# A change to a kernel

A Trainium2 kernel in raw Bass. Each change is traced through the code before it is run; then its result is given, and at the end why.

## The inputs

From the reference program:

~~~python
kernel_name = 'mk_dlrm_tower_d1_rec_r8_4ed4d6'
~~~

The reference program's inputs, by name, type and shape:

~~~text
r_dense_features: float32 [2048, 128]
ids: int32 [2048, 26]
tbl_0: float32 [12500, 128]
tbl_1: float32 [1000, 128]
tbl_2: float32 [1250, 128]
tbl_3: float32 [1000, 128]
tbl_4: float32 [1000, 128]
tbl_5: float32 [1000, 128]
tbl_6: float32 [1000, 128]
tbl_7: float32 [12500, 128]
tbl_8: float32 [12500, 128]
tbl_9: float32 [125000, 128]
tbl_10: float32 [1000, 128]
tbl_11: float32 [1250, 128]
tbl_12: float32 [1000, 128]
tbl_13: float32 [12500, 128]
tbl_14: float32 [1000, 128]
tbl_15: float32 [1250, 128]
tbl_16: float32 [1000, 128]
tbl_17: float32 [1000, 128]
tbl_18: float32 [12500, 128]
tbl_19: float32 [12500, 128]
tbl_20: float32 [1000, 128]
tbl_21: float32 [12500, 128]
tbl_22: float32 [12500, 128]
tbl_23: float32 [1000, 128]
tbl_24: float32 [1250, 128]
tbl_25: float32 [1000, 128]
W_top1: float32 [607, 512]
b_top1: float32 [512]
W_top2: float32 [512, 256]
b_top2: float32 [256]
W_top3: float32 [256, 1]
~~~

## The kernel

This version passes the check below. Lines that stand in the diff are not repeated here, as marked.

~~~python
from contextlib import ExitStack
from itertools import accumulate
import concourse.bass as bass
from concourse import mybir
# ... lines 5 to 11 stand in the diff
COLUMNS = GATHERED + ONE_HOT
CH = 256
NCH = B // CH
TILES = CH // 128
GROUPS = CH // 4
FW = F + 1
KT = 8
KP = ROWS // KT
SPLIT = KP // 16 * 16
# ... lines 21 to 37 stand in the diff
TR_SLOTS = TILES * TR_HALF
PAIRS = (NO + 1) // 2
# ... lines 40 to 79 stand in the diff
    return i % ROW_RING, landed
def wait(eng, sem, value):
    if value > 0:
        eng.wait_ge(sem, value)
def dlrm_tower(nc, dense_t, ids_gather, ids_one_hot, tables, w1_dense, w1_z, w2, b2, w3, out):
    f32, f32r, i32 = mybir.dt.float32, mybir.dt.float32r, mybir.dt.int32
    ALU, ACT = mybir.AluOpType, mybir.ActivationFunctionType
    ctx = ExitStack()
    with ctx:
        def sb(name, shape, dt=f32):
            return ctx.enter_context(nc.sbuf_tensor(name, shape, dt))
        def banks(name, n):
            return [ctx.enter_context(nc.psum_tensor(f"{name}{i}", [128, 512], f32)) for i in range(n)]
        def sem(name):
            return ctx.enter_context(nc.semaphore(name))
        ident = sb("ident", [128, 128])
        first_row = sb("first_row", [128, 1])
        table_hi = sb("table_hi", [128, NO, KT, D], f32r)
        table_lo = sb("table_lo", [128, NO, KT, D], f32r)
        idx = sb("idx", [128, NCH * TILES * NG], i32)
        rows = sb("rows", [128, ROW_RING, TR_TABLES, D])
        idb = sb("idb", [128, ID_RING, 2, CH], i32)
        one_hot = sb("one_hot", [128, OH_RING, CH], f32r)
# ... lines 103 to 141 stand in the diff
        oh_used = sem("oh_used")
        t_done = sem("t_done")
        et_copied = sem("et_copied")
# ... lines 145 to 153 stand in the diff
        h1_hi_done = sem("h1_hi_done")
        h1_split = sem("h1_split")
        h2_sums = sem("h2_sums")
        h2_done = sem("h2_done")
        y_sums = sem("y_sums")
        y_copied = sem("y_copied")
        y_out = sem("y_out")
        waits_apart = sem("waits_apart")
        block = ctx.enter_context(nc.Block())
        def apart(eng):
            eng.sem_inc(waits_apart, 1)
        def et_tile(tile):
# ... lines 166 to 181 stand in the diff
                c, i = divmod(pair, PAIRS)
                before, half = divmod(pair - ID_RING, PAIRS)
                wait(sp, oh_ready, (before * NO + min(2 * half + 2, NO)) * KT)
                n = min(2, NO - 2 * i)
                src = ids_one_hot[c:c + 1, 2 * i:2 * i + n, :]
                sp.dma_start(idb[:, pair % ID_RING, 0:n, :], src.broadcast_to([128, n, CH]))\
                    .then_inc(idb_in[pair % ID_RING], 16)
            def load_dense(c):
                wait(sp, xt_copied, c - 1)
                wait(sp, x_split, c - 1)
                sp.dma_start(xt[c % 2][:, :], dense_t[:, c * CH:(c + 1) * CH]).then_inc(xt_in[c % 2], 16)
            first = TILES * NG
            sp.dma_start(idx[:, 0:first], ids_gather[:, 0:first]).then_inc(idx_in[0], 16)
            load_ids(0)
            for n, f in enumerate(ONE_HOT):
                if n >= STAGES:
                    sp.wait_ge(table_lo_done, n - STAGES + 1)
                src = tables[f].rearrange("(p k) d -> p k d", k=KT)
                sp.dma_start(table[n][0:SPLIT], src[0:SPLIT]).then_inc(table_in[n], 16)
# ... lines 201 to 226 stand in the diff
            nc.gpsimd.iota(first_row[:, :], [[0, 1]], base=0, channel_multiplier=KT,
                           allow_small_or_imprecise_dtypes=True).then_inc(consts, 1)
            pool.wait_ge(consts, 2)
            nc.gpsimd.affine_select(out=ident[:, :], in_=ident[:, :], compare_op=ALU.not_equal, fill=1.0,
                                    base=0, pattern=[[-1, 128]], channel_multiplier=1).then_inc(consts, 1)
            pool.wait_ge(idx_in[0], 16)
            for i in range(NCH * TR_SLOTS):
                if i == TR_SLOTS:
                    pool.wait_ge(idx_in[1], 16)
                wait(pool, t_done, i - ROW_RING + 1)
                apart(pool)
                tile, j = divmod(i, TR_HALF)
                for n in range(SIZES[j]):
                    k = FIELD_AT[j] + n
                    nc.gpsimd.indirect_dma_start(
# ... lines 242 to 247 stand in the diff
                act.wait_ge(table_in[n], 32)
                nc.scalar.copy(table_hi[0:KP, n], table[n][0:KP]).then_inc(table_hi_done, 1)
            for n in range(STAGES):
                table_hi_part(n)
            for kind, c, n in PLAN:
                if kind == "O" and n == 0:
                    wait(act, g_done, (c - 1) * G_BANKS + G_BANKS // 2)
                    if c == 1:
                        act.wait_ge(table_lo_done, NO)
# ... lines 257 to 269 stand in the diff
                    last.then_inc(et_copied, 1)
                if kind == "O" and c == 0 and n + STAGES < NO:
                    table_hi_part(n + STAGES)
# ... lines 273 to 279 stand in the diff
                    bank = n // 2
# ... lines 281 to 303 stand in the diff
                        nc.scalar.activation(h1_parts[0][:, 2 * half:2 * half + 2, :],
                                             m_ps[half][:, :].rearrange("p (m b) -> p m b", m=2), ACT.Relu)\
                            .then_inc(h1_hi_done, 1)
                if kind == "M":
                    act.wait_ge(h2_sums, c + 1)
                    wait(act, y_out, c * 16)
                    for m in range(2):
                        last = nc.scalar.activation(h2[:, m, :], m_ps[0][:, m * CH:(m + 1) * CH], ACT.Relu,
                                                    bias=b2s[:, m:m + 1])
                    last.then_inc(h2_done, 1)
                if kind == "Y":
                    act.wait_ge(y_sums, c + 1)
                    nc.scalar.copy(y, m_ps[1][0:1, 0:CH]).then_inc(y_copied, 1)
                    act.wait_ge(y_copied, c + 1)
                    act.dma_start(out[:, c * CH:(c + 1) * CH], y).then_inc(y_out, 16)
            act.wait_ge(y_out, NCH * 16)
        @block.vector
        def _(dve):
            for bank in g_ps:
                nc.vector.memset(bank[:, 0:G_GROUPS * F], 0.0).then_inc(g_cleared, 1)
            def split_parts(parts, src, hi_done, count, done):
                hi, lo = parts
                nc.vector.tensor_copy(hi, src).then_inc(hi_done, 1)
                dve.wait_ge(hi_done, count)
                nc.vector.tensor_tensor(lo, src, hi.bitcast(f32), ALU.subtract).then_inc(done, 1)
            def table_lo_part(n):
                dve.wait_ge(table_hi_done, n + 1)
                nc.vector.tensor_tensor(table_lo[0:KP, n], table[n][0:KP], table_hi[0:KP, n].bitcast(f32),
                                        ALU.subtract).then_inc(table_lo_done, 1)
            def build(unit):
                c, n = divmod(unit, NO)
                pair = c * PAIRS + n // 2
                if n % 2 == 0:
                    dve.wait_ge(idb_in[pair % ID_RING], (pair // ID_RING + 1) * 16)
                for k in range(KT):
                    at = unit * KT + k
                    wait(dve, oh_used, at - OH_RING + 1)
                    nc.vector.tensor_scalar(one_hot[0:KP, at % OH_RING, :], idb[0:KP, pair % ID_RING, n % 2, :],
                                            first_row[0:KP, 0:1], float(k), ALU.subtract, ALU.is_equal)\
# ... lines 343 to 384 stand in the diff
                        hi, lo = [t[:, 2 * half:2 * half + 2, :] for t in h1_parts]
                        nc.vector.scalar_tensor_tensor(lo, m_ps[half][:, :].rearrange("p (m b) -> p m b", m=2), 0.0,
                                                       hi.bitcast(f32), ALU.max, ALU.subtract).then_inc(h1_split, 1)
# ... lines 388 to 396 stand in the diff
                        rhs = zt_parts[b][:, k - 1, :] if k else x_parts[b][:, :]
                        last = nc.tensor.matmul(m_ps[m // 2][:, m % 2 * CH:(m % 2 + 1) * CH],
                                                w1_parts[a][:, k, m * 128:(m + 1) * 128], rhs,
                                                start=k == m % 2 == 0 and (a, b) == (0, 0),
                                                stop=k == KZ and m % 2 == 1 and (a, b) == (0, 1))
# ... lines 402 to 418 stand in the diff
                        for part in (table_hi, table_lo):
                            last = nc.tensor.matmul(ps[:, n % 2 * CH:(n % 2 + 1) * CH], part[0:KP, n, k, :],
                                                    one_hot[0:KP, at % OH_RING, :], start=k == 0 and part is table_hi,
                                                    stop=k == KT - 1 and part is table_lo)
                        last.then_inc(oh_used, 1)
                if kind == "G":
                    bank = n // 2
                    if c == 0 and n == 0:
                        pe.wait_ge(g_cleared, 2)
                    if n % (G_STEPS // 2) == 0:
                        slot = (n // (G_STEPS // 2) + 1) * TR_HALF - 1
                        pe.wait_ge(et_copied, max(EMPTIED["T", c, slot], EMPTIED["O", c, (NO - 1) // 2 * 2]) + 1)
                        pe.wait_ge(xt_copied, c + 1)
                    if n % 2 == 0:
                        wait(pe, g_copied, c * G_BANKS + bank - 1)
                    e = et_tile(TILES * c + n // (G_STEPS // 2))
# ... lines 435 to 468 stand in the diff
                    pe.wait_ge(x_split, c + 1)
                    wait(pe, h1_split, 2 * c)
# ... lines 471 to 477 stand in the diff
                        for k in range(4):
                            if m == 0 and k == 0:
                                pe.wait_ge(h1_split, 2 * c + 1)
                            if m == 0 and k == 2:
                                pe.wait_ge(h1_split, 2 * c + 2)
                            for a, b in ((0, 0), (1, 0), (0, 1)):
                                last = nc.tensor.matmul(m_ps[0][:, m * CH:(m + 1) * CH],
                                                        w2_parts[a][:, k, m * 128:(m + 1) * 128],
                                                        h1_parts[b][:, k, :],
                                                        start=k == 0 and (a, b) == (0, 0),
                                                        stop=k == 3 and (a, b) == (0, 1))
                    last.then_inc(h2_sums, 1)
                if kind == "Y":
                    pe.wait_ge(h2_done, c + 1)
                    for k in range(H2 // 128):
                        last = nc.tensor.matmul(m_ps[1][0:1, 0:CH], w3s[:, k:k + 1], h2[:, k, :],
                                                start=k == 0, stop=k == H2 // 128 - 1)
                    last.then_inc(y_sums, 1)
def kernel(**inputs):
    import numpy as np
    import concourse.bacc as bacc
    from concourse.bass_utils import run_bass_kernel_spmd
    nc = bacc.Bacc("TRN2", target_bir_lowering=False, num_devices=1)
    arrays = {}
    def give(name, a):
        a = np.ascontiguousarray(a)
# ... lines 504 to 516 stand in the diff
        give("ids_one_hot", one_hot),
        [give(f"tbl_{f}_in", np.asarray(inputs[f"tbl_{f}"])) for f in range(F)],
        give("w1_dense", np.concatenate([w1[:D], w1[D + F + NPAIR:]])),
        give("w1_z", w1_z),
        give("w2", np.asarray(inputs["W_top2"])),
        give("b2", np.asarray(inputs["b_top2"]).reshape(H2 // 128, 128).T),
        give("w3", np.asarray(inputs["W_top3"]).reshape(H2 // 128, 128).T),
    ]
    out = nc.dram_tensor("out", (1, B), mybir.dt.float32, kind="ExternalOutput").ap()
    dlrm_tower(nc, *args, out)
    r = run_bass_kernel_spmd(nc, [arrays], core_ids=[0])
    return r.results[0]["out"].reshape(B, 1)
~~~

## The check

Each version is built for the chip and then run in the instruction-level simulator with its race detector on. The run must end, and the outputs must be finite and agree with the reference within bounds. A version can fail by a data race, a semaphore race, a deadlock, NaN or inf, wrong values, a read of memory that it has not written, or a refusal by the build. The simulator fills memory that was never written with NaN and refuses most reads of bytes that still belong to an earlier tile.

## Change 1, to the kernel above

~~~diff
--- before.py
+++ after.py
@@ -5,7 +5,7 @@
 B, F, D = 2048, 26, 128
 H1, H2 = 512, 256
 NPAIR = F * (F - 1) // 2
-ONE_HOT = (1, 3, 4, 5, 6, 10, 12, 14, 16)
+ONE_HOT = (1, 3, 4, 5, 6, 10, 12, 14, 16, 17)
 ROWS = 1000
 GATHERED = tuple(f for f in range(F) if f not in ONE_HOT)
 NO, NG = len(ONE_HOT), len(GATHERED)
@@ -21,17 +21,18 @@
 TILE_W = 128 * FW
 ET_TILES = 3
 PHASE = [(step[0], int(step[1:])) for step in (
-    "T0 G4 G5 O5 T1 G6 G7 X0 O6 T2 A0 A1 O7 T3 A2 A3 O8 Z0 Z1 K0 T4 Z2 K1 "
-    "T5 G0 G1 K2 T6 G2 G3 T7 O0 T8 O1 M0 O2 T9 O3 Y0 O4").split()]
+    "T0 O5 G4 G5 O6 G6 G7 T1 X0 O7 D0 D1 O8 T2 Z0 D2 K0 O9 T3 D3 D4 D5 Z1 K1 G0 G1 T4 D6 O0 G2 G3 D7 O1 T5 D8 "
+    "O2 Z2 T6 K2 O3 T7 O4 M0 Y0").split()]
 AHEAD = 5
+LAST_SP, LAST_ACT, LAST_POOL = (0, 1), (2,), (3,)
 G_STEPS = 8
 def later(kind, n):
     if kind == "O" and n < AHEAD:
         return 1
-    return -1 if kind in "AZXKMY" or kind == "G" and n >= G_STEPS // 2 else 0
-PLAN = [(kind, p + later(kind, n), n) for p in range(-1, NCH + 1) for kind, n in PHASE
+    return -1 if kind in "DZXKMY" or kind == "G" and n >= G_STEPS // 2 else 0
+PLAN = [(kind, p + later(kind, n), n) for p in range(-1, NCH + 2) for kind, n in PHASE
         if 0 <= p + later(kind, n) < NCH]
-SIZES = (4, 4, 3, 3, 3)
+SIZES = (4, 4, 4, 4)
 FIELD_AT = list(accumulate(SIZES, initial=0))
 TR_TABLES = max(SIZES)
 TR_HALF = len(SIZES)
@@ -40,40 +41,36 @@
 G_BANKS = 4
 G_GROUPS = GROUPS // G_BANKS
 ID_RING = 2
-OH_RING = 16
+OH_RING = 12
 ROW_RING = 6
-STAGES = 4
+STAGES = 5
 def ends_pair(n):
     return n % 2 == 1 or n == NO - 1
 STARTED = [x for x in PLAN if x[0] == "T" or x[0] == "O" and x[2] % 2 == 0]
 SLOT = {x: i for i, x in enumerate(STARTED)}
 EMPTIED = {(kind, c, n - n % 2 if kind == "O" else n): i for i, (kind, c, n) in enumerate(
     x for x in PLAN if x[0] == "T" or x[0] == "O" and ends_pair(x[2]))}
-A_BANKS = -(-F // 8)
-PACKS = [(i // 8, (i, i + 2), i // 4 * 4 + 1 + i % 2) for i in range(F - 2) if i % 4 < 2] + \
-    [(A_BANKS - 1, (i,), i + 1) for i in (F - 2, F - 1)]
-PACK_AT = list(accumulate([len(cols) * (FW - f) for _, cols, f in PACKS], initial=0))
-KZ = -(-PACK_AT[-1] // 128)
+BLOCKS = ((6, 4, 0, 0), (14, 4, 0, 80), (10, 4, 1, 0), (0, 2, 1, 64), (22, 2, 1, 116), (24, 2, 1, 124),
+          (2, 2, 2, 0), (4, 2, 2, 48), (18, 4, 2, 92))
+KZ = 3
 ZW = KZ * 128
-A_USES = A_BANKS + KZ
-W_LOADS = 16 * (KZ + 5)
-W_READY = 3 + 2 * (1 + KZ)
+W_READY = 1 + 2 * (KZ + 2)
+BIAS_ROW = ZW - 1
+QUARTERS = 4
+ET_BANKS = 4
+LANDED = [16 * QUARTERS * sum(block[2] == part for block in BLOCKS) for part in range(KZ)]
 def z_inputs():
-    rows = []
-    for _, cols, f in PACKS:
-        for i in cols:
-            for j in range(f, FW):
+    rows = [-1] * ZW
+    for i0, n, part, at in BLOCKS:
+        for j in range(i0 + 1, FW):
+            for i in range(i0, i0 + n):
+                r = part * 128 + at + (j - i0 - 1) * n + i - i0
                 if j == F:
-                    rows.append(D + COLUMNS[i])
+                    rows[r] = D + COLUMNS[i]
                 elif j > i:
                     a, b = sorted((COLUMNS[i], COLUMNS[j]))
-                    rows.append(D + F + a * (F - 1) - a * (a - 1) // 2 + b - a - 1)
-                else:
-                    rows.append(-1)
-    return rows + [-1] * (ZW - len(rows))
-def a_use(c, i):
-    use = c * A_USES + i
-    return use % 2, use // 2 + 1
+                    rows[r] = D + F + a * (F - 1) - a * (a - 1) // 2 + b - a - 1
+    return rows
 def rows_use(c, n):
     i = c * TR_SLOTS + n
     landed = sum(16 * SIZES[j % TR_HALF] for j in range(i % ROW_RING, i + 1, ROW_RING))
@@ -103,39 +100,40 @@
         xt = [sb(f"xt{i}", [128, CH]) for i in range(2)]
         et = sb("et", [128, ET_TILES * TILE_W])
         gram = sb("gram", [128, GROUPS * F])
-        spare = et[:, (ET_TILES - 1) * TILE_W:]
-        staging = [spare[:, n * KT * D:(n + 1) * KT * D] for n in range(STAGES - 1)] + [gram[:, 0:KT * D]]
-        table = [staging[n % STAGES].rearrange("p (k d) -> p k d", k=KT) for n in range(NO)]
-        raw = [n for n in range(NO) if n % STAGES < STAGES - 1]
-        w2_raw = staging[raw[-2] % STAGES]
-        w1_late = staging[raw[-1] % STAGES]
-        w1_again = w1_late[:, 0:H1]
-        z = sb("z", [128, 4, ZW])
+        zt_raw = sb("zt_raw", [128, KZ, CH])
         x_parts = [sb(f"x_{part}", [128, CH], f32r) for part in ("hi", "lo")]
         zt_parts = [sb(f"zt_{part}", [128, KZ, CH], f32r) for part in ("hi", "lo")]
         h1_parts = [sb(f"h1_{part}", [128, H1 // 128, CH], f32r) for part in ("hi", "lo")]
         h2 = sb("h2", [128, H2 // 128, CH])
         y = h2[0:1, 0, :]
+        spare = et[:, (ET_TILES - 1) * TILE_W:]
+        raw = sb("raw", [128, 1024])
+        W = KT * D
+        staging = [spare[:, 0:W], spare[:, W:2 * W], spare[:, 2 * W:3 * W], gram[:, 0:W]] + \
+            [raw[:, i * W:(i + 1) * W] for i in range(STAGES - 4)]
+        table = [staging[n % STAGES].rearrange("p (k d) -> p k d", k=KT) for n in range(NO)]
+        flat_h2, flat_z = [t[:, :, :].rearrange("p a b -> p (a b)") for t in (h2, zt_raw)]
+        w1_raw = [flat_h2, flat_z[:, 0:H1], raw[:, 0:H1], spare[:, W:W + H1]]
+        w1_again = raw[:, H1:2 * H1]
+        w2_raw = spare[:, 0:W]
         w1_parts = [sb(f"w1_{part}", [128, 1 + KZ, H1], f32r) for part in ("hi", "lo")]
-        flat_z = z[:, :, :].rearrange("p a b -> p (a b)")
-        w1_raw = [flat_z[:, i * H1:(i + 1) * H1] for i in range(KZ)] + [w1_late[:, H1:2 * H1]]
         w2_parts = [sb(f"w2_{part}", [128, H1 // 128, H2], f32r) for part in ("hi", "lo")]
         w3s = sb("w3s", [128, H2 // 128])
         b2s = sb("b2s", [128, H2 // 128])
-        et_ps = banks("et_ps", 2)
+        et_ps = banks("et_ps", ET_BANKS)
         g_ps = banks("g_ps", 2)
-        a_ps = banks("a_ps", 2)
         m_ps = banks("m_ps", 2)
         idx_in = [sem(f"idx_in{i}") for i in range(2)]
         idb_in = [sem(f"idb_in{i}") for i in range(ID_RING)]
         table_in = [sem(f"table_in{n}") for n in range(NO)]
         xt_in = [sem(f"xt_in{i}") for i in range(2)]
-        w_in = sem("w_in")
+        w_in = [sem(f"w_in{i}") for i in range(KZ + 3)]
         consts = sem("consts")
         table_hi_done = sem("table_hi_done")
         table_lo_done = sem("table_lo_done")
         w_ready = sem("w_ready")
-        z_cleared = sem("z_cleared")
+        one_set = sem("one_set")
+        z_in = [sem(f"z_in{n}") for n in range(KZ)]
         g_cleared = sem("g_cleared")
         rows_in = [sem(f"rows_in{j}") for j in range(ROW_RING)]
         oh_ready = sem("oh_ready")
@@ -145,9 +143,8 @@
         xt_copied = sem("xt_copied")
         g_done = sem("g_done")
         g_copied = sem("g_copied")
-        a_done = sem("a_done")
-        a_free = [sem(f"a_free{i}") for i in range(2)]
         zt_hi_done = sem("zt_hi_done")
+        zt_split = sem("zt_split")
         x_hi_done = sem("x_hi_done")
         x_split = sem("x_split")
         h1_sums = sem("h1_sums")
@@ -166,16 +163,16 @@
             return et[:, tile % ET_TILES * TILE_W:(tile % ET_TILES + 1) * TILE_W]
         def et_fields(tile, f, n):
             return et_tile(tile).rearrange("d (b f) -> d f b", f=FW)[:, f:f + n, :]
-        def z_pieces(n, a_bank):
-            for at, (bank, cols, f) in zip(PACK_AT, PACKS):
-                if bank == n:
-                    half = cols[0] % 2 * GROUPS
-                    i = cols[0] % 8 // 2
-                    dst = z[0:GROUPS, :, at:at + len(cols) * (FW - f)]
-                    src = a_bank[half:half + GROUPS, :].rearrange("g (i q f) -> g i q f", i=4, q=4)
-                    yield dst.rearrange("g q (i f) -> g i q f", i=len(cols)), src[:, i:i + len(cols), :, f:FW]
-        def by_act(c, n):
-            return c == NCH - 1 and n % 2 == 1
+        def move_block(eng, c, n, quarters):
+            i0, width, part, at = BLOCKS[n]
+            for q in quarters:
+                src = gram[32 * q + i0 + 1:32 * q + FW, i0 * GROUPS:(i0 + width) * GROUPS]
+                dst = zt_raw[at:at + width * (F - i0), part, q * GROUPS:(q + 1) * GROUPS]
+                eng.dma_start(dst, src.rearrange("j (i g) -> j i g", i=width)).then_inc(z_in[part], 16)
+        def await_gram(eng, c):
+            eng.wait_ge(g_copied, (c + 1) * G_BANKS)
+            eng.wait_ge(one_set, 1)
+            wait(eng, zt_split, c * KZ)
         @block.sync
         def _(sp):
             def load_ids(pair):
@@ -201,26 +198,33 @@
                 sp.dma_start(table[n][SPLIT:KP], src[SPLIT:KP]).then_inc(table_in[n], 16)
                 if n == 1:
                     load_ids(1)
-                if n == 2:
+                if n == 4:
                     load_dense(0)
-                if n >= STAGES and n % 2 == 1:
-                    load_ids(n // 2)
+                if n >= STAGES - 1:
+                    load_ids(n - STAGES + 3)
+            loaded = NO - STAGES + 3
             sp.dma_start(idx[:, first:], ids_gather[:, first:]).then_inc(idx_in[1], 16)
             load_dense(1)
+            sp.wait_ge(table_lo_done, 7)
+            sp.dma_start(w1_raw[0], w1_dense[0:D, :]).then_inc(w_in[0], 16)
+            sp.dma_start(w1_again, w1_dense[D:, :]).then_inc(w_in[0], 16)
             for k in range(KZ):
-                src = w1_z[(k - 1) * 128:k * 128, :] if k else w1_dense[0:D, :]
-                sp.dma_start(w1_raw[k], src).then_inc(w_in, 16)
-            sp.dma_start(b2s[:, :], b2).then_inc(w_in, 16)
-            sp.dma_start(w3s[:, :], w3).then_inc(w_in, 16)
-            sp.wait_ge(table_lo_done, NO)
+                sp.dma_start(w1_raw[1 + k], w1_z[k * 128:(k + 1) * 128, :]).then_inc(w_in[1 + k], 16)
             sp.dma_start(w2_raw.rearrange("p (k n) -> p k n", n=H2), w2.rearrange("(k p) n -> p k n", p=128))\
-                .then_inc(w_in, 16)
-            sp.dma_start(w1_again, w1_dense[D:, :]).then_inc(w_in, 16)
-            sp.dma_start(w1_raw[KZ], w1_z[(KZ - 1) * 128:, :]).then_inc(w_in, 16)
-            for pair in range(NO // 2, NCH * PAIRS):
-                load_ids(pair)
-                if pair % PAIRS == 0 and pair // PAIRS >= 2:
-                    load_dense(pair // PAIRS)
+                .then_inc(w_in[KZ + 1], 16)
+            sp.dma_start(b2s[:, :], b2).then_inc(w_in[KZ + 2], 16)
+            sp.dma_start(w3s[:, :], w3).then_inc(w_in[KZ + 2], 16)
+            for kind, c, n in PLAN:
+                if kind == "O" and ends_pair(n):
+                    pair = c * PAIRS + n // 2 + ID_RING
+                    if loaded <= pair < NCH * PAIRS:
+                        load_ids(pair)
+                        if pair % PAIRS == 0 and pair // PAIRS >= 2:
+                            load_dense(pair // PAIRS)
+                if kind == "D":
+                    if n == 0:
+                        await_gram(sp, c)
+                    move_block(sp, c, n, range(QUARTERS) if c < NCH - 1 else LAST_SP)
         @block.gpsimd
         def _(pool):
             nc.gpsimd.memset(ident[:, :], 0.0).then_inc(consts, 1)
@@ -242,6 +246,10 @@
                         out=rows[:, i % ROW_RING, n, :], out_offset=None, in_=tables[GATHERED[k]],
                         in_offset=bass.IndirectOffsetOnAxis(idx[:, tile * NG + k:tile * NG + k + 1], 0))\
                         .then_inc(rows_in[i % ROW_RING], 16)
+            if LAST_POOL:
+                await_gram(pool, NCH - 1)
+                for n in range(len(BLOCKS)):
+                    move_block(pool, NCH - 1, n, LAST_POOL)
         @block.scalar
         def _(act):
             def table_hi_part(n):
@@ -257,13 +265,13 @@
                         act.wait_ge(w_ready, W_READY)
                     act.wait_ge(xt_in[c % 2], (c // 2 + 1) * 16)
                     for t in range(TILES):
-                        last = nc.scalar.copy(et_fields(TILES * c + t, F, 1)[:, 0, :],
-                                              xt[c % 2][:, t * 128:(t + 1) * 128])
+                        last = nc.scalar.copy(et_fields(TILES * c + t, F, 1)[:, 0, :].rearrange("d (q g) -> d q g", q=4),
+                                              xt[c % 2][:, :].rearrange("d (q t g) -> d t q g", q=4, t=TILES)[:, t])
                     last.then_inc(xt_copied, 1)
                 if kind == "O" and ends_pair(n):
                     act.wait_ge(oh_used, (c * NO + n + 1) * KT)
                     held = n % 2 + 1
-                    src = et_ps[SLOT["O", c, n - n % 2] % 2][:, 0:held * CH]\
+                    src = et_ps[SLOT["O", c, n - n % 2] % ET_BANKS][:, 0:held * CH]\
                         .rearrange("d (f t b) -> d t f b", f=held, t=TILES)
                     for t in range(TILES):
                         last = nc.scalar.copy(et_fields(TILES * c + t, NG + n - n % 2, held), src[:, t])
@@ -273,7 +281,7 @@
                 if kind == "T":
                     act.wait_ge(t_done, c * TR_SLOTS + n + 1)
                     tile, j = divmod(c * TR_SLOTS + n, TR_HALF)
-                    src = et_ps[SLOT["T", c, n] % 2][:, 0:SIZES[j] * 128]
+                    src = et_ps[SLOT["T", c, n] % ET_BANKS][:, 0:SIZES[j] * 128]
                     nc.scalar.copy(et_fields(tile, FIELD_AT[j], SIZES[j]),
                                    src.rearrange("d (f b) -> d f b", f=SIZES[j])).then_inc(et_copied, 1)
                 if kind == "G" and n % 2 == 1:
@@ -281,23 +289,26 @@
                     act.wait_ge(g_done, c * G_BANKS + bank + 1)
                     if c == 0 and n == 1:
                         act.wait_ge(table_lo_done, NO)
+                    if c > 0 and n == 1:
+                        for part in range(KZ):
+                            act.wait_ge(z_in[part], c * LANDED[part])
                     dst = gram[:, :].rearrange("p (f g) -> p g f", f=F)[:, bank * G_GROUPS:(bank + 1) * G_GROUPS, :]
                     src = g_ps[bank % 2][:, 0:G_GROUPS * F].rearrange("p (g f) -> p g f", f=F)
                     nc.scalar.copy(dst, src).then_inc(g_copied, 1)
-                if kind == "A" and by_act(c, n):
-                    bank, use = a_use(c, n)
-                    act.wait_ge(a_done, c * A_USES + n + 1)
-                    for dst, src in z_pieces(n, a_ps[bank]):
-                        last = nc.scalar.copy(dst, src)
-                    last.then_inc(a_free[bank], 1)
+                if kind == "D" and c == NCH - 1 and LAST_ACT:
+                    if n == 0:
+                        await_gram(act, c)
+                    move_block(act, c, n, LAST_ACT)
                 if kind == "Z":
-                    act.wait_ge(a_done, c * A_USES + A_BANKS + n + 1)
-                    src = a_ps[a_use(c, A_BANKS + n)[0]][:, 0:CH].rearrange("z (q g) -> z q g", q=4)
-                    nc.scalar.copy(zt_parts[0][:, n, :].rearrange("z (g q) -> z q g", q=4), src)\
-                        .then_inc(zt_hi_done, 1)
+                    act.wait_ge(z_in[n], (c + 1) * LANDED[n])
+                    if c == 0:
+                        act.wait_ge(w_ready, W_READY)
+                    wait(act, h1_sums, 2 * c)
+                    nc.scalar.copy(zt_parts[0][:, n, :], zt_raw[:, n, :]).then_inc(zt_hi_done, 1)
                 if kind == "K" and n == KZ - 1:
                     if c == 0:
-                        act.wait_ge(w_in, W_LOADS)
+                        act.wait_ge(w_ready, W_READY)
+                        act.wait_ge(w_in[KZ + 2], 32)
                     wait(act, h2_sums, c)
                     for half in range(2):
                         act.wait_ge(h1_sums, 2 * c + half + 1)
@@ -343,42 +354,36 @@
                         .then_inc(oh_ready, 1)
                 if unit + 1 < NO:
                     table_lo_part(unit + 1)
-            def split_weights():
-                dve.wait_ge(w_in, W_LOADS)
-                split_parts([t[:, :, :] for t in w2_parts], w2_raw.rearrange("p (k n) -> p k n", n=H2),
-                            w_ready, 1, w_ready)
-                nc.vector.tensor_tensor(w1_raw[0], w1_raw[0], w1_again, ALU.add).then_inc(w_ready, 1)
-                dve.wait_ge(w_ready, 3)
-                for k in range(1 + KZ):
-                    split_parts([t[:, k, :] for t in w1_parts], w1_raw[k], w_ready, 2 * k + 4, w_ready)
-                dve.wait_ge(w_ready, W_READY)
-                nc.vector.memset(z[0:GROUPS, :, PACK_AT[-1]:ZW], 0.0).then_inc(z_cleared, 1)
-                dve.wait_ge(z_cleared, 1)
-                nc.vector.memset(z[0:GROUPS, :, PACK_AT[-1]:PACK_AT[-1] + 1], 1.0).then_inc(z_cleared, 1)
+            def split_weights(k):
+                if k == 0:
+                    dve.wait_ge(w_in[0], 32)
+                    nc.vector.tensor_tensor(w1_raw[0], w1_raw[0], w1_again, ALU.add).then_inc(w_ready, 1)
+                    dve.wait_ge(w_ready, 1)
+                else:
+                    dve.wait_ge(w_in[k], 16)
+                if k <= KZ:
+                    split_parts([t[:, k, :] for t in w1_parts], w1_raw[k], w_ready, 2 * k + 2, w_ready)
+                else:
+                    split_parts([t[:, :, :] for t in w2_parts], w2_raw.rearrange("p (k n) -> p k n", n=H2),
+                                w_ready, 2 * k + 2, w_ready)
+            nc.vector.memset(zt_raw[96:128, KZ - 1, :], 1.0).then_inc(one_set, 1)
             dve.wait_ge(consts, 3)
             table_lo_part(0)
             build(0)
             for kind, c, n in PLAN:
                 if kind == "O" and c * NO + n + 1 < NCH * NO:
                     build(c * NO + n + 1)
-                if kind == "G" and c == 0 and n == G_STEPS // 2 - 1:
-                    split_weights()
-                if kind == "G" and n == G_STEPS // 2:
+                if kind == "G" and c == 0 and n < 4:
+                    for k in ((0, 1), (2,), (3,), (4,))[n]:
+                        split_weights(k)
+                if kind == "G" and n == 7:
                     wait(dve, h1_sums, 2 * c)
                     dve.wait_ge(xt_in[c % 2], (c // 2 + 1) * 16)
                     split_parts([t[:, :] for t in x_parts], xt[c % 2][:, :], x_hi_done, c + 1, x_split)
-                if kind == "A" and not by_act(c, n):
-                    bank, use = a_use(c, n)
-                    dve.wait_ge(a_done, c * A_USES + n + 1)
-                    for dst, src in z_pieces(n, a_ps[bank]):
-                        last = nc.vector.tensor_copy(dst, src)
-                    last.then_inc(a_free[bank], 1)
                 if kind == "Z":
-                    bank, use = a_use(c, A_BANKS + n)
                     dve.wait_ge(zt_hi_done, c * KZ + n + 1)
-                    hi, lo = [t[:, n, :].rearrange("z (g q) -> z q g", q=4) for t in zt_parts]
-                    nc.vector.tensor_tensor(lo, a_ps[bank][:, 0:CH].rearrange("z (q g) -> z q g", q=4),
-                                            hi.bitcast(f32), ALU.subtract).then_inc(a_free[bank], 1)
+                    nc.vector.tensor_tensor(zt_parts[1][:, n, :], zt_raw[:, n, :], zt_parts[0][:, n, :].bitcast(f32),
+                                            ALU.subtract).then_inc(zt_split, 1)
                 if kind == "K" and n == KZ - 1:
                     for half in range(2):
                         dve.wait_ge(h1_hi_done, 2 * c + half + 1)
@@ -388,9 +393,6 @@
         @block.tensor
         def _(pe):
             pe.wait_ge(consts, 3)
-            def wait_a(c, i):
-                bank, use = a_use(c, i)
-                pe.wait_ge(a_free[bank], use)
             def first_layer(c, k):
                 for m in range(4):
                     for a, b in ((0, 0), (1, 0), (0, 1)):
@@ -402,17 +404,17 @@
                     if k == KZ and m % 2 == 1:
                         last.then_inc(h1_sums, 1)
             for kind, c, n in PLAN:
-                if (kind == "T" or kind == "O" and n % 2 == 0) and SLOT[kind, c, n] >= 2:
-                    pe.wait_ge(et_copied, EMPTIED[STARTED[SLOT[kind, c, n] - 2]] + 1)
+                if (kind == "T" or kind == "O" and n % 2 == 0) and SLOT[kind, c, n] >= ET_BANKS:
+                    pe.wait_ge(et_copied, EMPTIED[STARTED[SLOT[kind, c, n] - ET_BANKS]] + 1)
                 if kind == "T":
                     place, landed = rows_use(c, n)
-                    ps = et_ps[SLOT["T", c, n] % 2]
+                    ps = et_ps[SLOT["T", c, n] % ET_BANKS]
                     pe.wait_ge(rows_in[place], landed)
                     for k in range(SIZES[n % TR_HALF]):
                         last = nc.tensor.transpose(ps[:, k * 128:(k + 1) * 128], rows[:, place, k, :], ident[:, :])
                     last.then_inc(t_done, 1)
                 if kind == "O":
-                    ps = et_ps[SLOT["O", c, n - n % 2] % 2]
+                    ps = et_ps[SLOT["O", c, n - n % 2] % ET_BANKS]
                     for k in range(KT):
                         at = (c * NO + n) * KT + k
                         pe.wait_ge(oh_ready, at + 1)
@@ -435,34 +437,11 @@
                     for i in range(GROUPS // G_STEPS):
                         grp = n * GROUPS // G_STEPS + i
                         for q in range(4):
-                            at, col = (4 * grp + q) % 128 * FW, grp % G_GROUPS * F
+                            at, col = (32 * q + grp % 32) * FW, grp % G_GROUPS * F
                             last = nc.tensor.matmul(g_ps[bank % 2][32 * q:32 * q + FW, col:col + F], e[:, at:at + FW],
                                                     e[:, at:at + F], start=True, stop=True)
                     if n % 2 == 1:
                         last.then_inc(g_done, 1)
-                if kind == "A":
-                    if n == 0:
-                        pe.wait_ge(g_copied, (c + 1) * G_BANKS)
-                    if c * A_USES + n >= 2:
-                        wait_a(c, n - 2)
-                    a_bank = a_ps[a_use(c, n)[0]]
-                    apart(pe)
-                    for i in range(8 * n, min(8 * n + 8, F), 2):
-                        last = nc.tensor.transpose(a_bank[:, i % 8 * 64:i % 8 * 64 + 128],
-                                                   gram[:, i * GROUPS:(i + 2) * GROUPS], ident[:, :])
-                    last.then_inc(a_done, 1)
-                if kind == "Z":
-                    pe.wait_ge(z_cleared, 2)
-                    if n == 0:
-                        wait_a(c, A_BANKS - 1)
-                    wait_a(c, A_BANKS + n - 2)
-                    apart(pe)
-                    a_bank = a_ps[a_use(c, A_BANKS + n)[0]]
-                    for q in range(4):
-                        last = nc.tensor.transpose(a_bank[:, q * GROUPS:(q + 1) * GROUPS],
-                                                   z[0:GROUPS, q, n * 128:(n + 1) * 128],
-                                                   ident[0:GROUPS, 0:GROUPS])
-                    last.then_inc(a_done, 1)
                 if kind == "X":
                     if c == 0:
                         pe.wait_ge(w_ready, W_READY)
@@ -471,7 +450,7 @@
                     wait(pe, y_copied, c)
                     first_layer(c, 0)
                 if kind == "K":
-                    wait_a(c, A_BANKS + n)
+                    pe.wait_ge(zt_split, c * KZ + n + 1)
                     first_layer(c, n + 1)
                 if kind == "M":
                     for m in range(2):
@@ -504,13 +483,14 @@
         arrays[name] = a
         return nc.dram_tensor(name, a.shape, mybir.dt.from_np(a.dtype), kind="ExternalInput").ap()
     ids = np.asarray(inputs["ids"])
-    gather = ids[:, list(GATHERED)].reshape(NCH * TILES, 128, NG).transpose(1, 0, 2).reshape(128, NCH * TILES * NG)
-    one_hot = ids[:, list(ONE_HOT)].reshape(NCH, CH, NO).transpose(0, 2, 1)
+    gather = ids[:, list(GATHERED)].reshape(NCH, QUARTERS, TILES, 32, NG).transpose(1, 3, 0, 2, 4)\
+        .reshape(128, NCH * TILES * NG)
+    one_hot = ids[:, list(ONE_HOT)].reshape(NCH, QUARTERS, TILES, 32, NO).transpose(0, 4, 2, 1, 3).reshape(NCH, NO, CH)
     w1 = np.asarray(inputs["W_top1"])
     z_rows = np.array(z_inputs())
     w1_z = np.zeros((ZW, H1), w1.dtype)
     w1_z[z_rows >= 0] = w1[z_rows[z_rows >= 0]]
-    w1_z[PACK_AT[-1]] = np.asarray(inputs["b_top1"])
+    w1_z[BIAS_ROW] = np.asarray(inputs["b_top1"])
     args = [
         give("dense_t", np.asarray(inputs["r_dense_features"]).T),
         give("ids_gather", gather),
~~~

### Trace

1. Hunks in order.
- ONE_HOT grows from 9 to 10, so NO=10, NG=16, PAIRS=5.
- PHASE is rewritten; A steps become D (gram moves); SIZES becomes (4,4,4,4), so TR_HALF=4 and TR_SLOTS=8; PLAN's range is one longer.
- OH_RING goes 16→12 and STAGES 4→5. BLOCKS and LANDED replace PACKS.
- Buffers: `z` leaves; `zt_raw` and `raw` arrive; `staging`, `w1_raw` and `w2_raw` are re-aliased.
- PSUM: `et_ps` has 4 banks, `a_ps` is removed.
- Semaphores: `w_in` becomes a list; `one_set`, `z_in` and `zt_split` are new; `a_*` leave.
- SP: the table-load loop issues id loads at other trips, then come weights, then a PLAN loop with ids, dense and D moves. Pool gains last-chunk moves.
- ACT: batch order within a chunk, z_in waits, Z from `zt_raw`. DVE: `split_weights(k)` per step. PE: et slots mod 4, Gram columns, A and Z removed.
- Host: ids reordered, bias row at ZW-1.

2. Space. PSUM: 4+2+2 = 8 banks, exactly full. SBUF bytes per partition: table_hi and table_lo 81920, idx 1024, rows 12288, idb 4096, one_hot 12288, ident and first_row 516, xt 2048, et 41472, gram 6656, zt_raw 3072, x 2048, zt 6144, h1 8192, h2 2048, raw 4096, w1 16384, w2 8192, w3s and b2s 16. The sum is 212500. The Trainium skill's SBUF page gives about 208 KiB usable. It fits with about 300 bytes left; rounding the three tiny tensors up to 32 bytes costs under 100.

3. Staging aliases. `table[n]` is `staging[n % 5]`: n=5 spare 0, 6 spare 1, 7 spare 2, 8 gram, 9 raw. Question: does `w1_again` (`raw[:, H1:2 * H1]`) overwrite table 9 after only `sp.wait_ge(table_lo_done, 7)`? That wait covers tables 0 to 6 alone. SP first executes every `load_ids` of the loop, however, so any stronger order comes from those. At n=9 the call is `load_ids(7)`, with divmod(5,5) = (1,0), waiting for oh_ready ≥ (10+2)*8 = 96, unit 11 built. DVE issues table_lo(9) before that, so the overwrite is held back if SP ever gets there. Whether SP gets there is the next question.

4. SP's new loop: `if n >= STAGES - 1:` `load_ids(n - STAGES + 3)`. With STAGES=5: n=4→pair 2, 5→3, 6→4, 7→5, 8→6, 9→7. Each call waits `wait(sp, oh_ready, (before * NO + min(2 * half + 2, NO)) * KT)` with `divmod(pair - ID_RING, PAIRS)`:
- n=4, pair 2: (0,0), oh_ready ≥ 16, unit 1 built.
- n=5, pair 3: (0,1), ≥ 32, unit 3.
- n=6, pair 4: (0,2), ≥ 48, unit 5.
- n=7, pair 5: (0,3), ≥ 64, unit 7.
- n=8, pair 6: (0,4), ≥ min(10,10)*8 = 80, unit 9.
- n=9, pair 7: ≥ 96, unit 11.
Each wait sits after the DMAs of table n and before those of table n+1, on one instruction stream.

5. What DVE needs to reach those values. `build(unit)` increments oh_ready once for each k, eight times, then runs `if unit + 1 < NO:` `table_lo_part(unit + 1)`. So DVE's order is lo(0), build 0, lo(1), build 1, lo(2), and so on. Unit u is built only after lo(u). `table_lo_part(n)` waits `table_hi_done` ≥ n+1, and ACT increments that after `act.wait_ge(table_in[n], 32)`, which both halves of table n's load must meet.

6. Trips against each other.
- n=4: unit 1 needs lo(1), table 1 loaded. Closes.
- n=6: unit 5 needs lo(5); table 5 was issued at n=5, behind table_lo_done ≥ 1. Closes.
- n=7: unit 7 needs lo(7); table 7 is issued in that same trip before the wait, behind table_lo_done ≥ 3. ACT's `table_hi_part(n + STAGES)` for 7 comes after O2, and build 7 is entered at O6, so that order closes too.
- n=8: unit 9 needs lo(9), which needs table_hi(9), which needs table_in[9] ≥ 32. Table 9's two DMAs are issued only in trip n=9, after this very wait.

7. Can anything else raise oh_ready or load table 9? When build(8) finishes its k loop, oh_ready is 9*8 = 72. DVE then stands in lo(9) at `dve.wait_ge(table_hi_done, n + 1)`, value 10. ACT, at O4 of chunk 0, runs `table_hi_part(9)` and stands at `table_in[9]`. SP stands at oh_ready ≥ 80. The only printed increment of oh_ready is in `build`, and the only printed table loads are in this SP loop. The cycle SP → DVE → ACT → SP is closed: a deadlock on every schedule. The old loop called `load_ids(n // 2)` at odd n only, pairs 2 and 3, so it demanded no more than unit 3. The new mapping also demands the last unit of chunk 0 with a table still outstanding.

8. Is something met earlier? ACT and PE before that point: for chunk 0, O0 to O4 come from p=-1, and PE's `oh_used` lets ring 12 advance, since build waits at-11. et slots: `SLOT - ET_BANKS` with 4 banks names a step at least four starts back, earlier in PLAN, so `EMPTIED` is defined. The `one_set` memset starts at partition 96 of zt_raw's last part, columns 512 to 767 of flat_z, apart from `flat_z[:, 0:H1]`. Staging of tables 5 to 8 reuses 0 to 3 behind `table_lo_done, n - STAGES + 1`. Nothing races there.

9. Build legality. `move_block` reads gram partitions 32q+i0+1 to 32q+26, and writes `width * (F - i0)` partitions: block (6,4,0,0) gives 80, block (14,4,0,80) gives 48 at 80, to 128. Part 1: 64 at 0, 52 at 64, 8 at 116, 4 at 124, ending at 128. Part 2: 48 at 0, 44 and 48 at 48..., where (4,2,2,48) gives 2*22 = 44 to 92, and (18,4,2,92) gives 32 to 124. Rows 124 to 127 keep the memset's 1.0, and BIAS_ROW is row 127. Source and destination have the same count but different dims ([20,4,64] against [80,64]); the Trainium skill does not say that the builder refuses that, and the partitions come from dim 0 on both sides.

10. Remaining places, briefly. `LANDED` counts 16*4 per block; part 0 has 2 blocks, 128. For the last chunk SP, ACT and Pool split the quarters 0,1 / 2 / 3, which still gives four. `w_in[KZ + 2]` reaches 32 by b2 and w3. All these lie past the point where SP stops.

11. Weighing. The cycle of steps 6 and 7 is certain and is met in the first chunk, before any weight is loaded or output written. The one competing risk is a refusal by the builder over the moves' unequal dims, which nothing printed supports. The forecast is a hang: SP waits for unit 9's one-hots, DVE and ACT for table 9.

Verdict before the run: it deadlocks (chance of passing: 5 in 100).

### Result

The version deadlocked.

~~~text
DeadlockException: Deadlock detected!
simulate(): machine quiescent with 25 timeline(s) still parked — deadlock:
  core 0 I-1421: parked on SemWait { wait: SyncWait { sync_type: semaphore, id: 113, ant_name: Some("table_in9"), wait_mode: sem_ge_imm, wait_value: Some(32), wait_reg: None }, receive_overhead_ns: 8 }
  core 0 I-2131: parked on SemWait { wait: SyncWait { sync_type: semaphore, id: 123, ant_name: Some("table_hi_done"), wait_mode: sem_ge_imm, wait_value: Some(10), wait_reg: None }, receive_overhead_ns: 7 }
[cut]
~~~

## Trying a fix

Steps 6 and 7 found it: `table_in9` ≥ 32 is ACT's wait, `table_hi_done` ≥ 10 is DVE's; SP's line is cut. The repair keeps early id loads within chunk 0's pairs. That removes step 3's accidental cover of table 9 in `raw`, so the weight loads must wait for `NO`.

~~~diff
--- before.py
+++ after.py
@@ -201,10 +201,10 @@
                 if n == 4:
                     load_dense(0)
-                if n >= STAGES - 1:
+                if STAGES - 1 <= n < PAIRS + STAGES - 3:
                     load_ids(n - STAGES + 3)
-            loaded = NO - STAGES + 3
+            loaded = PAIRS
             sp.dma_start(idx[:, first:], ids_gather[:, first:]).then_inc(idx_in[1], 16)
             load_dense(1)
-            sp.wait_ge(table_lo_done, 7)
+            sp.wait_ge(table_lo_done, NO)
             sp.dma_start(w1_raw[0], w1_dense[0:D, :]).then_inc(w_in[0], 16)
             sp.dma_start(w1_again, w1_dense[D:, :]).then_inc(w_in[0], 16)
~~~

Trips 4, 5 and 6 load pairs 2, 3 and 4 and wait for units 1, 3 and 5, whose tables are already issued. Tables 7 to 9 then follow without an id wait. `table_lo_done` ≥ 10 needs unit 8, which reads pair 4, so that wait closes too. Pairs 5 onward come from the plan loop, after SP has issued the weight loads that DVE's splits wait for. The main risk is a later fault, hidden so far, in the gram moves or left-out lines. Chance of passing: 82 in 100.

The patched version stopped with an error in the simulator.

~~~text
RuntimeError: Attempt to update semaphore #127 z_in0 in software dma but it must start at 0 and instead its value is 928
~~~

### A second try, on top of the first

The run got past the deadlock: the first cause held, and its patch uncovered a second fault. `z_in0` must start at 0 for a software DMA but stands at 928. Seven chunks of `LANDED[0]` = 128 give 896, and two moves of the last chunk add 32. Those come from the SP and ACT queues. In the last chunk `move_block(pool, NCH - 1, n, LAST_POOL)` then increments the same `z_in[part]` from Pool, whose DMAs are software ones. The change's shared semaphore list is the slip. Pool's moves need semaphores of their own, and ACT's Z step must wait for both counts. Emptying `LAST_POOL` would also serve, but it would drop the third issuer that the change adds. All three parts are mended alike.

~~~diff
--- before.py
+++ after.py
@@ -135,4 +135,5 @@
         one_set = sem("one_set")
         z_in = [sem(f"z_in{n}") for n in range(KZ)]
+        z_pool = [sem(f"z_pool{n}") for n in range(KZ)]
         g_cleared = sem("g_cleared")
         rows_in = [sem(f"rows_in{j}") for j in range(ROW_RING)]
@@ -164,10 +165,10 @@
         def et_fields(tile, f, n):
             return et_tile(tile).rearrange("d (b f) -> d f b", f=FW)[:, f:f + n, :]
-        def move_block(eng, c, n, quarters):
+        def move_block(eng, c, n, quarters, moved=z_in):
             i0, width, part, at = BLOCKS[n]
             for q in quarters:
                 src = gram[32 * q + i0 + 1:32 * q + FW, i0 * GROUPS:(i0 + width) * GROUPS]
                 dst = zt_raw[at:at + width * (F - i0), part, q * GROUPS:(q + 1) * GROUPS]
-                eng.dma_start(dst, src.rearrange("j (i g) -> j i g", i=width)).then_inc(z_in[part], 16)
+                eng.dma_start(dst, src.rearrange("j (i g) -> j i g", i=width)).then_inc(moved[part], 16)
         def await_gram(eng, c):
             eng.wait_ge(g_copied, (c + 1) * G_BANKS)
@@ -250,5 +251,5 @@
                 await_gram(pool, NCH - 1)
                 for n in range(len(BLOCKS)):
-                    move_block(pool, NCH - 1, n, LAST_POOL)
+                    move_block(pool, NCH - 1, n, LAST_POOL, z_pool)
         @block.scalar
         def _(act):
@@ -301,5 +302,7 @@
                     move_block(act, c, n, LAST_ACT)
                 if kind == "Z":
-                    act.wait_ge(z_in[n], (c + 1) * LANDED[n])
+                    by_pool = LANDED[n] // QUARTERS * len(LAST_POOL) if c == NCH - 1 else 0
+                    act.wait_ge(z_in[n], (c + 1) * LANDED[n] - by_pool)
+                    wait(act, z_pool[n], by_pool)
                     if c == 0:
                         act.wait_ge(w_ready, W_READY)
~~~

Each `z_pool` semaphore is zero at Pool's first move and only Pool raises it. In the last chunk part 0 waits for 1024 - 32 = 992 on `z_in0` and 32 on `z_pool0`; parts 1 and 2 follow the same arithmetic. The gram copy's waits concern full earlier chunks only, so they stay right. SP and ACT still share `z_in`, which remains a small risk, and the final values have not been compared yet. Chance of passing: 87 in 100.

The patched version passed the check.

The run confirms that the deadlock is gone, the software-DMA refusal too, and the values agree; the patched version was not run on a chip. It cures both faults and keeps the three issuers. The wait for `NO` was not tested alone. Only the two loads into `raw` need it, so it orders the other weight loads more strictly than they need. "Those come from the SP and ACT queues" is unproven: the message names no queue. "Emptying `LAST_POOL` would also serve" holds only if quarter 3 is also given to SP or ACT; otherwise nobody moves it and the Z step's wait is never met.

## Why change 1 failed

The deciding rule comes from the code: a queue's wait must not depend on a load that the same queue issues later. The original kernel was protected by `load_ids(n // 2)` at odd n, which never asked for more than unit 3. A chip would hang too (not run); the Trainium skill's page on debugging hangs lists unsatisfiable semaphore waits as a cause.

The runs showed a second fault. The Trainium skill's DMA page asks for a dedicated semaphore that is 0 at its first DMA use. Pool's moves broke this by joining a count that hardware-generated DMAs had already raised. Before the change Pool moved no gram blocks, and its gathers raised only their own `rows_in`. With `z_pool`, Pool's share is counted apart, and the Z step waits for both sums before it reads `zt_raw`.

The trace in hindsight. Steps 4 to 7 decided the first fault. Recounted: pairs 2 to 7 ask for 16, 32, 48, 64, 80 and 96, against 72 reachable after `build(8)`; the SBUF sum is 212500, leaving about 300; part 0 lands 128.

One false wording stands in step 9: "44 and 48 at 48". Only 44 rows stand at 48, ending at 92, as the same sentence then says.

The first result shows that the build accepted the moves' unequal dims, the doubt left in steps 9 and 11. Step 3 saw that `w1_again` was held back only by the id loads. Cutting those loads short would have exposed table 9 in `raw`, so the patched version waits for `NO`; no run showed that race.

Step 10 counted the quarters of the last chunk rightly but did not ask which kind of DMA raises each semaphore. It set the place aside because it lies past the point where SP stops, and the second fault was there.

To carry over. When prefetches that wait on ring space are added to, or retimed in, a loop that still issues loads on the same queue, compute each trip's wait value and check that the work meeting it needs only loads already issued, above all in the trips just before the last. Where DMAs of one transfer are split over several queues, give the software-generated ones a semaphore of their own that is 0 at its first use.
